# Point-graph attention layers, a grouped state-space scan and a feed-forward block

A Trainium2 kernel in Tile, and a series of changes to it. Each change is traced through the code, then its result is given.

The kernel runs three parts in turn on a residual `xt` held in SBUF. `graph_part` ranks the points of each batch along space-filling curves with TensorE compares, places features by one-hot matmuls, and for eight (group, layer) entries of 43 blocks each computes attention over ten neighbours, with block stages spread over lags 0 to 4 of one loop. While one entry runs, the generator `prep` prepares the next, and neighbour differences rotate through three `DD` and `DX` slots. `scan_part` does projections, convolutions and a masked scan per head, and `ffn_part` a low-rank-adapted feed-forward block. Tile inserts every semaphore from the traced order of reads and writes, and tags with `bufs` slots bound how far the engines run ahead.

## The inputs

The reference program's inputs, by name, type and shape:

~~~text
x: float32 [16, 32, 512]
ctx_4096: float32 [16, 512, 512]
L0_xattn_W_lin1: float32 [64, 256]
L0_xattn_b_lin1: float32 [64]
L0_xattn_W_lin2: float32 [64, 256]
L0_xattn_b_lin2: float32 [64]
L0_xattn_W_conv1: float32 [32, 64]
L0_xattn_W_conv2: float32 [64, 64]
L0_xattn_W_conv3: float32 [32, 128]
L0_attn_norm_w: float32 [512]
L0_attn_in_proj_w: float32 [18560, 512]
L0_attn_conv_w: float32 [10240, 4]
L0_attn_conv_b: float32 [10240]
L0_attn_dt_bias: float32 [128]
L0_attn_A_log: float32 [128]
L0_attn_Dp: float32 [128]
L0_attn_gnorm_w: float32 [8192]
L0_attn_out_proj_w: float32 [512, 8192]
L0_ffn_w1q: float32 [1376, 128]
L0_ffn_a1: float32 [2, 512]
L0_ffn_b1: float32 [1376, 2]
L0_ffn_w3q: float32 [1376, 128]
L0_ffn_a3: float32 [2, 512]
L0_ffn_b3: float32 [1376, 2]
L0_ffn_w2q: float32 [512, 344]
L0_ffn_a2: float32 [2, 1376]
L0_ffn_b2: float32 [512, 2]
~~~

## The kernel

This version passes the check below. Parts that the changes do not touch are left out, as marked.

~~~python
from contextlib import ExitStack
import concourse.bass as bass
import concourse.tile as tile
from concourse import mybir
from concourse.masks import make_identity
from concourse._compat import with_exitstack
F32 = mybir.dt.float32
F16 = mybir.dt.float16
BF16 = mybir.dt.bfloat16
I32 = mybir.dt.int32
AF = mybir.ActivationFunctionType
ALU = mybir.AluOpType
AX = mybir.AxisListType
PSUM = bass.MemoryType.PSUM
DRAM = bass.MemoryType.DRAM
P = 128
B = 16
C = 32
D = 512
NBG = 4
M = 4
K = 10
NG = 12
NGRP = -(-D // NG)
NB = 3
QB = NB * K
NJ = NG // NB
NI = NJ * 4
CB = 3
NCH = -(-NGRP // CB)
CW = CB * NG * K
CN = CB * NG
BITS = 10
EPS = 1e-5
KR = 10
BIG = float(1 << 24)
SM = 1.0 / float(32.0 ** 0.5)
H_M, G_M, SEQ = 128, 8, 32
D_INNER = 8192
NT = D_INNER // P
TG = NT // G_M
HT = 86
NHT = 16
LEAD = 5
PREP = 45
@with_exitstack
def kernel_body(ctx: ExitStack, tc: tile.TileContext, I, out):
    nc = tc.nc
    const = ctx.enter_context(tc.tile_pool(name="const", bufs=1))
    dram = ctx.enter_context(tc.tile_pool(name="dram", bufs=1, space=DRAM))
    id32 = const.tile([P, P], F32, name="id32")
    make_identity(nc, id32)
    ones = const.tile([P, P], F32, name="ones")
    nc.vector.memset(ones, 1.0)
    xt = const.tile([P, NBG, D], F32, name="xt")
    nc.sync.dma_start(out=xt, in_=I["x"].rearrange("(g p) n -> p g n", p=P))
    def rstd_steps(pool, dst, var, k, key):
        t = pool.tile([P, k], F32, tag="rs_t", name=f"rst_{key}")
        nc.vector.tensor_scalar(t, var, EPS, None, ALU.add)
        s = pool.tile([P, k], F32, tag="rs_s", name=f"rss_{key}")
        nc.scalar.activation(s, t, AF.Ln)
        r = pool.tile([P, k], F32, tag="rs_r", name=f"rsr_{key}")
        nc.scalar.activation(r, s, AF.Exp, scale=-0.5)
        yield
        h = pool.tile([P, k], F32, tag="rs_h", name=f"rsh_{key}")
        nc.vector.tensor_tensor(h, r, r, ALU.mult)
        nc.vector.tensor_tensor(h, h, t, ALU.mult)
        nc.vector.tensor_scalar(h, h, -0.5, 1.5, ALU.mult, ALU.add)
        nc.vector.tensor_tensor(dst, r, h, ALU.mult)
    def rstd(*args):
        for _ in rstd_steps(*args):
            pass
    def layernorm_steps(pool, dst, src, key):
        st = pool.tile([P, 6], F32, tag="ln_st", name=f"lnst_{key}")
        nc.vector.bn_stats(st, src)
        mv = pool.tile([P, 2], F32, tag="ln_mv", name=f"lnmv_{key}")
        nc.vector.bn_aggr(mv, st)
        r = pool.tile([P, 1], F32, tag="ln_r", name=f"lnr_{key}")
        yield from rstd_steps(pool, r, mv[:, 1:2], 1, key)
        nc.vector.tensor_scalar(dst, src, mv[:, 0:1], r, ALU.subtract, ALU.mult)
    def layernorm(*args):
        for _ in layernorm_steps(*args):
            pass
    nc.scalar.preload_act_table_set("natural_log_exp_and_others")
    with ExitStack() as cx:
        graph_part(nc, tc, cx, I, dram, id32, ones, xt, layernorm_steps, rstd_steps)
    with ExitStack() as cx:
        scan_part(nc, tc, cx, I, id32, ones, xt, layernorm, rstd)
    with ExitStack() as cx:
        ffn_part(nc, tc, cx, I, id32, xt, layernorm, out)
def node_orders(nc, tc, I, dram, id32):
    own = dram.tile([M * B, KR, D], BF16, name="own")
    others = dram.tile([M * B, KR, D], BF16, name="others")
    with ExitStack() as cx:
        pool = cx.enter_context(tc.tile_pool(name="keys", bufs=1))
        tmp = cx.enter_context(tc.tile_pool(name="keys_tmp", bufs=3))
        ps = cx.enter_context(tc.tile_pool(name="keys_ps", bufs=2, space=PSUM))
        for dst, v, rows in ((own, -1.0, (0, 4)), (others, 1.0, (2, 7))):
            t = pool.tile([M * B, 3, D], BF16, name=f"sign{rows[0]}")
# ... lines 100 to 102 left out
        NX = 3 * B
        X = pool.tile([NX, D], F32, name="X")
        nc.sync.dma_start(out=X, in_=I["coords"])
        mn = pool.tile([NX, 1], F32, name="mn")
        nc.vector.tensor_reduce(mn, X, AX.X, ALU.min)
        mx = pool.tile([NX, 1], F32, name="mx")
        nc.vector.tensor_reduce(mx, X, AX.X, ALU.max)
        rng = pool.tile([NX, 1], F32, name="rng")
        nc.vector.tensor_tensor(rng, mx, mn, ALU.subtract)
        nc.vector.tensor_scalar(rng, rng, 1e-6, None, ALU.add)
        rc = pool.tile([NX, 1], F32, name="rc")
        nc.vector.reciprocal(rc, rng)
        q0 = pool.tile([NX, 1], F32, name="q0")
        nc.vector.tensor_scalar(q0, rc, float(2 ** BITS - 1), None, ALU.mult)
        nrng = pool.tile([NX, 1], F32, name="nrng")
        nc.vector.tensor_scalar(nrng, rng, -1.0, None, ALU.mult)
        top = pool.tile([NX, 1], F32, name="top")
        nc.vector.memset(top, float(2 ** BITS - 1))
        rem = pool.tile([NX, 1], F32, name="rem")
        nc.scalar.activation(rem, q0, AF.Identity, bias=top, scale=nrng)
        scale = pool.tile([NX, 1], F32, name="scale")
        nc.scalar.activation(scale, rem, AF.Identity, bias=q0, scale=rc)
        v = pool.tile([NX, D], F32, name="v")
        nc.vector.tensor_scalar(v, X, mn, scale, ALU.subtract, ALU.mult)
        vi = pool.tile([NX, D], I32, name="vi")
        nc.vector.tensor_copy(vi, v)
        vf = pool.tile([NX, D], F32, name="vf")
        nc.vector.tensor_copy(vf, vi)
        over = pool.tile([NX, D], F32, name="over")
# ... lines 132 to 134 left out
        pt = ps.tile([P, 4, NX], F32, tag="pt", name="pt")
        for c in range(4):
            nc.tensor.transpose(pt[:, c, :], vf[:, c * P:(c + 1) * P], id32[:NX, :NX])
        Q = pool.tile([P, 3, 4, B], I32, name="Q")
        nc.vector.tensor_copy(Q.rearrange("p a c b -> p c a b"), pt.rearrange("p c (a b) -> p c a b", a=3))
        N = 4 * B
        XX = pool.tile([P, 3, M, N], I32, name="XX")
        H = [pool.tile([P, 2, N], I32, name=f"H{i}") for i in range(3)]
# ... lines 143 to 149 left out
        def new(key):
            made.append(tmp.tile([P, 2 * N], I32, tag=key, name=f"{key}_{len(made)}"))
            return made[-1]
        def every_bit(src, k):
            m = new("m")
            nc.vector.tensor_scalar(m, src, 31 - k, 31, ALU.logical_shift_left, ALU.arith_shift_right)
            return m
# ... lines 157 to 174 left out
        t = pool.tile([P, 2 * N], I32, name="gray")
# ... lines 176 to 181 left out
        W = M * N
        xx = XX.rearrange("p i m n -> p (i m n)")
        for s, mask in ((16, 0x030000FF), (8, 0x0300F00F), (4, 0x030C30C3), (2, 0x09249249)):
            sp = tmp.tile([P, 3 * W], I32, tag="sp", name=f"sp{s}", bufs=2)
# ... lines 186 to 188 left out
        key = pool.tile([P, W], I32, name="key")
        nc.vector.scalar_tensor_tensor(key, parts[1], 1, parts[2], ALU.logical_shift_left, ALU.bitwise_or)
        nc.vector.scalar_tensor_tensor(key, parts[0], 2, key, ALU.logical_shift_left, ALU.bitwise_or)
        hi = pool.tile([P, W], I32, name="hi")
        nc.vector.tensor_scalar(hi, key, 15, None, ALU.logical_shift_right)
        idx = pool.tile([P, M, 4, B], I32, name="idx")
        nc.gpsimd.iota(idx, pattern=[[0, M], [P, 4], [0, B]], base=0, channel_multiplier=1)
        lo = pool.tile([P, W], I32, name="lo")
# ... lines 197 to 199 left out
        for nm, src, scale in (("KH", hi, float(1 << 26)), ("KL", lo, 1.0)):
            t = pool.tile([P, 4, M, B], F32, name=nm)
# ... lines 202 to 206 left out
        for nm, src, n, r0 in (("rh", keys[0], 2, 0), ("rl", keys[1], 3, 4)):
            pr = ps.tile([M * B, D], F32, tag="pr", name=f"p{nm}")
# ... lines 209 to 212 left out
            r = pool.tile([M * B, D], F32, name=nm)
            nc.scalar.copy(r, pr)
            for k in range(n):
                t = pool.tile([M * B, D], BF16, name=f"{nm}{k}")
# ... lines 217 to 222 left out
def graph_part(nc, tc, cx, I, dram, id32, ones, xt, layernorm_steps, rstd_steps):
    gc = cx.enter_context(tc.tile_pool(name="gconst", bufs=1))
    own, others = node_orders(nc, tc, I, dram, id32)
    idb = gc.tile([P, P], BF16, name="idb")
    make_identity(nc, idb)
    id30 = gc.tile([P, QB], F32, name="id30")
# ... lines 229 to 231 left out
    smc = gc.tile([P, 1], F32, name="smc")
    nc.vector.tensor_reduce(smc, id30, AX.X, ALU.add)
    nc.vector.tensor_scalar(smc, smc, SM, None, ALU.mult)
    it2 = gc.tile([P, D], F16, name="it2")
    nc.gpsimd.iota(it2, pattern=[[2, D]], base=-(D - 1), channel_multiplier=0, allow_small_or_imprecise_dtypes=True)
    NQ = NG * K
    mL = gc.tile([P, 4, 32], BF16, name="mL")
    mR = gc.tile([P, NI * QB], BF16, name="mR")
# ... lines 240 to 255 left out
    with tc.tile_pool(name="wprep", bufs=1) as wp, tc.tile_pool(name="wprep_ps", bufs=1, space=PSUM) as wps:
        for L, co in ((1, 32), (2, 64)):
            wa = wp.tile([64, P], F32, name=f"wa{L}")
            nc.sync.dma_start(out=wa, in_=I[f"wlA{L}"])
            wc = wp.tile([64, P], F32, name=f"wc{L}")
            nc.sync.dma_start(out=wc, in_=I[f"wlC{L}"])
            wt = wp.tile([64, co], F32, name=f"wt{L}")
            nc.sync.dma_start(out=wt, in_=I[f"wcT{L}"])
            bl = wp.tile([64, 1], F32, name=f"bl{L}")
            nc.sync.dma_start(out=bl, in_=I[f"bl{L}"])
            npair = co // 32
            pw = wps.tile([P, 4, co], F32, tag="pw", name=f"pw{L}")
# ... lines 268 to 272 left out
            wf = wp.tile([P, 4, co], F32, name=f"wf{L}")
            nc.vector.tensor_copy(wf, pw)
            WA = []
            for k in range(3):
                wk3 = gc.tile([P, 4, 4, co], BF16, name=f"WA{L}_{k}")
# ... lines 278 to 284 left out
            pc = wps.tile([P, co], F32, tag="pc", name=f"pc{L}")
# ... lines 286 to 291 left out
            WC = gc.tile([P, npair, P], F32, name=f"WC{L}")
# ... lines 293 to 296 left out
            wt4 = wp.tile([64, P], F32, name=f"wtr{L}")
# ... lines 298 to 300 left out
            pb = wps.tile([P, 1], F32, tag="pb", name=f"pb{L}")
            nc.tensor.matmul(pb, lhsT=wt4, rhs=bl, start=True, stop=True)
            HB = gc.tile([P, 1], F32, name=f"HB{L}")
            nc.vector.tensor_copy(HB, pb)
            layers.append((L, co, npair, WA, WC, HB))
        W3 = gc.tile([P, 4, P], F32, name="W3")
# ... lines 307 to 312 left out
    keep = cx.enter_context(tc.tile_pool(name="gkeep", bufs=1))
    big = cx.enter_context(tc.tile_pool(name="gbig", bufs=1))
    wk = cx.enter_context(tc.tile_pool(name="gwk", bufs=2))
    sm = cx.enter_context(tc.tile_pool(name="gsm", bufs=3))
    ps_s = cx.enter_context(tc.tile_pool(name="gps_s", bufs=2, space=PSUM))
    ps_2 = cx.enter_context(tc.tile_pool(name="gps_2", bufs=2, space=PSUM))
    ps_1 = cx.enter_context(tc.tile_pool(name="gps_1", bufs=1, space=PSUM))
    rank = keep.tile([P, 4, M, B], F32, name="rank")
    DD = [keep.tile([P, 4, CW + 8], F16, name=f"DD{k}") for k in range(3)]
    DX = [keep.tile([P, 4, 4, CW], F16, name=f"DX{k}") for k in range(3)]
    EN = [keep.tile([P, NI, 32], F32, name=f"EN{k}") for k in range(2)]
    for t in (*DD, *DX, *EN):
        nc.gpsimd.memset(t, 0.0)
    F0 = [keep.tile([P, D], F32, name=f"F0_{g}") for g in range(NBG)]
    F1 = [keep.tile([P, D], F32, name=f"F1_{g}") for g in range(NBG)]
    KS = []
    for k in range(2):
        kl = keep.tile([P, M, D], BF16, name=f"kl{k}")
        kr = keep.tile([P, D], BF16, name=f"kr{k}")
        nc.gpsimd.memset(kl, 0.0)
        nc.gpsimd.memset(kr, 1.0)
        KS.append((kl, kr))
    def load_keys(b):
        kl, kr = KS[b % 2]
        for m in range(M):
            nc.sync.dma_start(out=kr[32 * m:32 * m + KR], in_=others[m * B + b])
            nc.sync.dma_start(out=kl[32 * m:32 * m + KR, m], in_=own[m * B + b])
    def compare(b, c, m):
        kl, kr = KS[b % 2]
        t = ps_1.tile([P, D], F32, tag="misc", bufs=2, name=f"kd{b}_{m}_{c}")
        nc.tensor.matmul(t, lhsT=kl[:, m, c * P:(c + 1) * P], rhs=kr, start=True, stop=True)
        sg = wk.tile([P, D], BF16, tag="sgn", name=f"sgn{b}_{m}_{c}", bufs=1)
        nc.scalar.activation(sg, t, AF.Sign, accum_out=rank[:, c, m, b:b + 1])
    ranked = [0]
    def rank_step():
        n = ranked[0]
        if n == 4 * M * B:
            return
        b, k = divmod(n, 4 * M)
        if n == 0:
            load_keys(0)
        compare(b, *divmod(k, M))
        if k == 4 and b + 1 < B:
            load_keys(b + 1)
        ranked[0] += 1
    def prep(g, layer):
        L, co, npair, WA, WC, HB = layers[layer]
        key = f"{L}_{g}"
        src = (F0, F1)[layer][g]
        if layer == 0:
            yield from layernorm_steps(sm, src, xt[:, g], f"g{g}")
        dC = dram.tile([P, D], F32, name=f"dC{key}")
        nc.sync.dma_start(out=dC, in_=src)
        pf = ps_1.tile([P, 4, P], F32, tag="misc", bufs=2, name=f"pf{key}")
        for c in range(4):
            nc.tensor.transpose(pf[:, c], src[:, c * P:(c + 1) * P], id32)
        FT = wk.tile([P, 4, P], F32, tag="FT", name=f"FT{key}", bufs=1)
        nc.scalar.copy(FT, pf)
        yield
        F3 = [wk.tile([P, 4, P], BF16, tag=f"F3_{k}", name=f"F3_{k}{key}", bufs=1) for k in range(3)]
        for k in range(3):
            nc.vector.tensor_copy(F3[k], FT)
            if k < 2:
                nc.vector.tensor_tensor(FT, FT, F3[k], ALU.subtract)
                yield
        c16 = wk.tile([P, D], F16, tag="c16", name=f"c16{key}", bufs=1)
        nc.vector.tensor_copy(c16, src)
        yield
        c32 = wk.tile([P, D], F32, tag="c32", name=f"c32{key}", bufs=1)
        nc.vector.tensor_copy(c32, c16)
        yield
        hc = wk.tile([P, npair, D], F32, tag="hc", name=f"hc{key}")
        for pr in range(npair):
            ph = ps_1.tile([P, D], F32, tag="misc", bufs=2, name=f"ph{key}_{pr}")
# ... lines 387 to 389 left out
        crep = big.tile([P, 4, D], F32, tag="crep", name=f"crep{key}", bufs=2)
        later = []
        def copies():
            for b in range(4):
                for m in range(M):
                    r = 32 * b + 8 * m
                    nc.sync.dma_start(
                        out=crep[r:r + 8], in_=dC[32 * b:32 * b + 32].rearrange("(h c) n -> c h n", h=4)
                    )
        later.append([1, copies])
        def tick():
            for t in list(later):
                t[0] -= 1
                if t[0] <= 0:
                    later.remove(t)
                    t[1]()
        yield
        fs = big.tile([P, 4, D + 4], F32, tag="fs", name=f"fs{key}", bufs=2)
        pend = []
        def place():
            b, c, ohs, pp = pend.pop()
            for m, oh in ohs:
                for k in range(3):
                    nc.tensor.matmul(
                        pp[32 * m:32 * m + 32, :], lhsT=F3[k][:, c, 32 * b:32 * b + 32], rhs=oh,
                        start=(c == 0 and k == 0), stop=(c == 3 and k == 2),
                    )
            if c < 3:
                return
            so = wk.tile([P, D], F32, tag="so", name=f"so{key}_{b}", bufs=2)
            nc.scalar.copy(so, pp)
            dS = dram.tile([P, D], F32, name=f"dS{key}_{b}")
            def store():
                nc.sync.dma_start(out=dS, in_=so)
                later.append([3, spread])
            def spread():
                for m in range(M):
                    r = 32 * b + 8 * m
                    nc.sync.dma_start(
                        out=fs[r:r + 8, :, :D], in_=dS[32 * m:32 * m + 32].rearrange("(h c) n -> c h n", h=4)
                    )
            later.append([2, store])
        for b in range(4):
            while ranked[0] < 4 * M * (4 * g + b + 1):
                yield False
            pp = None
            for c in range(4):
                ohs = []
                for m in range(M):
                    oh = wk.tile([P, D], BF16, tag="oh", name=f"oh{key}_{b}_{m}_{c}", bufs=8)
                    nc.vector.tensor_scalar(
                        oh, it2, rank[:, c, m, 4 * g + b:4 * g + b + 1], None, ALU.is_equal
                    )
                    ohs.append((m, oh))
                    if m == 1:
                        tick()
                        yield
                if pend:
                    place()
                if c == 0:
                    pp = ps_1.tile([P, D], F32, tag="pp", name=f"pp{key}_{b}")
                pend.append((b, c, ohs, pp))
                tick()
                yield
        place()
        while later:
            tick()
            yield
        nc.vector.tensor_copy(fs[:, :, D:], fs[:, :, D - 1:D].to_broadcast([P, 4, 4]))
        made[key] = (fs, crep, hc)
    def differences(at, ch, r, slot):
        fs, crep, _ = made[at]
        d = DD[slot][:, :, :CW].rearrange("p h (n j) -> p h n j", j=K)
        n0, first = ch * CN, ch * CN + r * NG
        n1 = min(first + NG, D)
        half = K // 2
        if first == 0:
            for n in range(half):
                k = n + half + 1
                cen = crep[:, :, n:n + 1]
                nc.gpsimd.tensor_tensor(
                    d[:, :, n, :k], fs[:, :, :k], cen.to_broadcast([P, 4, k]), ALU.subtract
                )
                if k < K:
                    nc.gpsimd.tensor_tensor(
                        d[:, :, n, k:], fs[:, :, k - 1:k].to_broadcast([P, 4, K - k]),
                        cen.to_broadcast([P, 4, K - k]), ALU.subtract,
                    )
        m0 = max(first, half)
        a = fs[:, :, m0 - half:n1 - half]
        win = bass.AP(a.tensor, a.offset, [*a.ap, (1, K)])
        nc.gpsimd.tensor_tensor(
            d[:, :, m0 - n0:n1 - n0], win,
            crep[:, :, m0:n1].unsqueeze(3).to_broadcast([P, 4, n1 - m0, K]), ALU.subtract,
        )
        if n1 == D or r == CB - 1:
            for b in range(4):
                rb = slice(32 * b, 32 * b + 32)
                nc.sync.dma_start(out=DX[slot][rb, :, b], in_=DD[slot][rb, :, :CW])
    tails = []
    live = {}
    state = {}
    def begin(at):
        g, layer = order[at]
        L, co, npair, WA, WC, HB = layers[layer]
        key = keys[at]
        per = 4 // npair
        nst = -(-NGRP // per)
        mxo = wk.tile([P, npair, D], F32, tag="mxo", name=f"mxo{key}")
        stats = wk.tile([P, npair, nst, 6], F32, tag="stats", name=f"stats{key}")
        state[at] = key, co, npair, WA, made[key][2], per, mxo, stats
    def at_piece(at, gi):
        ch, r = divmod(gi, CB)
        return (at * NCH + ch) % 3, r * NQ
    def scores(at, gi):
        slot, c1 = at_piece(at, gi)
        d, dx = DD[slot], DX[slot]
        s = ps_s.tile([P, 512], F32, tag="s", name=f"s{at}_{gi}")[:, :NI * QB]
        nc.tensor.matmul(
            s, lhsT=mL.rearrange("p i q -> p (i q)"), rhs=mR, start=True, stop=False, skip_group_check=True
        )
        for j in range(NJ):
            c0 = c1 + j * QB
            for h in range(4):
                rh = slice(32 * h, 32 * h + 32)
                nc.tensor.matmul(
                    s[rh, j * 4 * QB:(j + 1) * 4 * QB].rearrange("p (b q) -> p b q", b=4),
                    lhsT=d[:, h, c0:c0 + 32], rhs=dx[:, h, :, c0:c0 + QB],
                    start=False, stop=(j == NJ - 1), skip_group_check=True,
                )
        live["s", at, gi] = s
    def greatest(at, gi):
        c = sm.tile([P, NI], BF16, tag="c", name=f"c{at}_{gi}")
        nc.vector.tensor_reduce(
            c, live["s", at, gi].rearrange("p (i q) -> p i q", q=QB), AX.X, ALU.max, negate=True
        )
        live["c", at, gi] = c
    def expo(at, gi):
        s, c = live.pop(("s", at, gi)), live.pop(("c", at, gi))
        nc.tensor.matmul(
            s, lhsT=idb, rhs=c.unsqueeze(2).to_broadcast([P, NI, QB]), start=False, stop=True,
            skip_group_check=True,
        )
        e = sm.tile([P, NI, QB], F32, tag="e1", name=f"e1{at}_{gi}", bufs=3)
        nc.scalar.activation(e, s.rearrange("p (i q) -> p i q", q=QB), AF.Exp, scale=smc)
        live["e1", at, gi] = e
    def sums(at, gi):
        e = live.pop(("e1", at, gi))
        z = sm.tile([P, NI], F32, tag="z", name=f"z{at}_{gi}")
        nc.vector.tensor_reduce(z, e, AX.X, ALU.add)
        live["z", at, gi] = e, z
    def shares(at, gi):
        e, z = live.pop(("z", at, gi))
        rz = sm.tile([P, NI], F32, tag="rz", name=f"rz{at}_{gi}")
        nc.vector.reciprocal(rz, z)
        en = EN[(at * NGRP + gi) % 2]
        nc.gpsimd.tensor_tensor(en[:, :, :QB], e, rz.unsqueeze(2).to_broadcast([P, NI, QB]), ALU.mult)
    def turn(at, gi):
        e = sm.tile([P, NI, 32], F32, tag="e2", name=f"e2{at}_{gi}", bufs=2)
        en = EN[(at * NGRP + gi) % 2]
        nc.vector.transpose(e.rearrange("p i q -> p (i q)"), en.rearrange("p i q -> p (i q)"))
        live["e2", at, gi] = e
    def mapped(at, gi):
        key, co, npair, WA = state[at][:4]
        slot, c1 = at_piece(at, gi)
        d = DD[slot]
        us = sm.tile([P, NJ, 4 * co], F32, tag="us", name=f"us{at}_{gi}", bufs=4)
        u = None
        nj = NJ // npair
        for j in range(NJ):
            c0 = c1 + j * QB
            jj = j % nj
            if jj == 0:
                u = ps_2.tile([P, nj, 4 * co], F32, tag="u", name=f"u{at}_{gi}_{j}")
            for k in range(3):
                for h in range(4):
                    rh = slice(32 * h, 32 * h + 32)
                    nc.tensor.matmul(
                        u[rh, jj], lhsT=d[:, h, c0:c0 + 32], rhs=WA[k][:, h].rearrange("p b o -> p (b o)"),
                        start=(jj == 0 and k == 0), stop=(k == 2), skip_group_check=True,
                    )
            if jj == nj - 1:
                nc.scalar.copy(us[:, j - jj:j + 1], u)
        live["us", at, gi] = us
    def outputs(at, gi):
        key, co, npair, WA, hc, per = state[at][:6]
        us, e = live.pop(("us", at, gi)), live.pop(("e2", at, gi))
        slot = gi % per
        if slot == 0:
            live["h", at] = ps_1.tile([P, npair, per * NQ], F32, tag="h", name=f"h{at}_{gi}")
        h = live["h", at]
        for j in range(NJ):
            for b in range(4):
                pr, r = divmod(b * co, P)
                q0 = slot * NQ + j * QB
                nc.tensor.matmul(
                    h[r:r + co, pr, q0:q0 + QB], lhsT=us[:, j, b * co:(b + 1) * co],
                    rhs=e[:, 4 * j + b, :QB], start=True, stop=True,
                )
        if slot == per - 1 or gi == NGRP - 1:
            live["full", at, gi] = h
    def reduce(at, gi):
        key, co, npair, WA, hc, per, mxo, stats = state[at]
        h = live.pop(("full", at, gi), None)
        if h is None:
            return
        f0 = (gi - gi % per) * NG
        nn = min((gi + 1) * NG, D) - f0
        hs = sm.tile([P, npair, per * NG, K], F32, tag="hs", name=f"hs{at}_{gi}", bufs=1)
        nc.vector.tensor_tensor(
            hs[:, :, :nn], h[:, :, :nn * K].rearrange("p r (n j) -> p r n j", j=K),
            hc[:, :, f0:f0 + nn].unsqueeze(3).to_broadcast([P, npair, nn, K]), ALU.add,
        )
        nc.vector.tensor_reduce(mxo[:, :, f0:f0 + nn], hs[:, :, :nn], AX.X, ALU.max)
# ... lines 604 to 607 left out
    def end(at):
# ... lines 609 to 611 left out
        for pr in range(npair):
            mv = sm.tile([P, 2], F32, tag="mv", name=f"mv{key}_{pr}")
            nc.vector.bn_aggr(mv, stats[:, pr].rearrange("p k s -> p (k s)"))
            r = sm.tile([P, 1], F32, tag="hr", name=f"hr{key}_{pr}")
            yield from rstd_steps(sm, r, mv[:, 1:2], 1, f"h{key}_{pr}")
            dst = F1[g] if layer == 0 else wk.tile([P, D], F32, tag=f"F2_{pr}", name=f"F2_{key}_{pr}", bufs=1)
# ... lines 618 to 621 left out
    def lrelu_norm(dst, src, mean, r, key):
        t = wk.tile([P, D], F32, tag="lr", name=f"lr{key}", bufs=1)
        nc.vector.tensor_scalar(t, src, mean, r, ALU.subtract, ALU.mult)
        yield
        nc.vector.scalar_tensor_tensor(dst, t, 0.2, t, ALU.mult, ALU.max)
        yield
    def finish(g, F2):
        p3 = ps_1.tile([P, D], F32, tag="misc", bufs=2, name=f"p3_{g}")
        for j, f in enumerate((F0[g], F1[g], *F2)):
            nc.tensor.matmul(p3, lhsT=W3[:, j], rhs=f, start=(j == 0), stop=(j == 3))
        h3 = wk.tile([P, D], F32, tag="h3", name=f"h3_{g}", bufs=1)
        nc.scalar.copy(h3, p3)
        yield
        n3 = wk.tile([P, D], F32, tag="n3", name=f"n3_{g}", bufs=1)
        yield from layernorm_steps(sm, n3, h3, f"f{g}")
        yield
        nc.vector.scalar_tensor_tensor(n3, n3, 0.2, n3, ALU.mult, ALU.max)
        nc.vector.tensor_tensor(xt[:, g], xt[:, g], n3, ALU.add)
    made = {}
    order = [(0, 0), (1, 0), (0, 1), (1, 1), (2, 0), (3, 0), (2, 1), (3, 1)]
    keys = [f"{layers[layer][0]}_{g}" for g, layer in order]
    for done in prep(*order[0]):
        if done is False:
            rank_step()
    for gi in range(LEAD):
        differences(keys[0], *divmod(gi, CB), gi // CB)
    def steps(at, gi):
        if tails:
            if next(tails[0], tails) is tails:
                tails.pop()
            return
        if at + 1 >= len(order):
            return
        if at + 1 not in ahead:
            if at > 0 and gi < 4:
                return
            ahead[at + 1] = [prep(*order[at + 1]), PREP]
        a = ahead[at + 1]
        for _ in range(2 if a[1] > NGRP - LEAD - 1 - gi else 1):
            if next(a[0], None) is False:
                break
            a[1] -= 1
    ahead = {}
    blocks = [(at, gi) for at in range(len(order)) for gi in range(NGRP)]
    with tc.manual_schedule():
        for it in range(len(blocks) + 4):
            def do(step, lag):
                if 0 <= it - lag < len(blocks):
                    step(*blocks[it - lag])
            at, gi = blocks[it] if it < len(blocks) else (len(order), 0)
            if gi == 0 and it < len(blocks):
                begin(at)
            do(expo, 1)
            do(turn, 3)
            do(scores, 0)
            do(reduce, 4)
            rank_step()
            do(greatest, 0)
            do(mapped, 0)
            do(sums, 1)
            steps(at, gi)
            do(shares, 1)
            if ranked[0] < 8 * 4 * M:
                rank_step()
            do(outputs, 3)
            if it + LEAD < len(blocks):
                to, g2 = blocks[it + LEAD]
                ch, r = divmod(g2, CB)
                if g2 == 0:
                    for _ in ahead[to][0]:
                        pass
                differences(keys[to], ch, r, (to * NCH + ch) % 3)
        for t in tails:
            for _ in t:
                pass
def scan_part(nc, tc, cx, I, id32, ones, xt, layernorm, rstd):
    sc = cx.enter_context(tc.tile_pool(name="sconst", bufs=1))
    wk = cx.enter_context(tc.tile_pool(name="swk", bufs=2))
    sm = cx.enter_context(tc.tile_pool(name="ssm", bufs=3))
    wpool = cx.enter_context(tc.tile_pool(name="sw", bufs=4))
    ps_p = cx.enter_context(tc.tile_pool(name="sps_p", bufs=2, space=PSUM))
    ps_m = cx.enter_context(tc.tile_pool(name="sps_m", bufs=2, space=PSUM))
    ps_y = cx.enter_context(tc.tile_pool(name="sps_y", bufs=2, space=PSUM))
    ps_o = cx.enter_context(tc.tile_pool(name="sps_o", bufs=2, space=PSUM))
    def load(name, shape):
        t = sc.tile(shape, F32, name=f"t_{name}")
        nc.sync.dma_start(out=t, in_=I[name])
        return t
    nw = load("norm_w", [P, 4])
    cw = load("conv_w", [P, 80, 4])
# ... lines 712 to 714 left out
    def bcast(name):
        t = sc.tile([P, H_M], F32, name=f"t_{name}")
        nc.sync.dma_start(out=t, in_=I[name].partition_broadcast(P))
        return t
    dtb = bcast("dt_bias")
    al = bcast("A_log")
    le = sc.tile([P, P], F32, name="le")
    gt = sc.tile([P, P], F32, name="gt")
    for t, base, cmul, op, b2, c2, s2 in ((le, 0, -1, ALU.is_ge, 0, 1, -32), (gt, 0, 1, ALU.is_gt, 31, -1, 32)):
        nc.gpsimd.memset(t, 1.0)
        nc.gpsimd.affine_select(
# ... lines 726 to 730 left out
    hT = sc.tile([P, 4, D], F32, name="hT")
    u = sc.tile([P, 4, D], F32, name="u")
    for q in range(4):
        layernorm(sm, u[:, q], xt[:, q], f"s{q}")
        nc.gpsimd.tensor_tensor(xt[:, q], xt[:, q], u[:, q], ALU.add)
        sq = wk.tile([P, D], F32, tag="usq", name=f"usq{q}")
        ms = sm.tile([P, 1], F32, tag="ms", name=f"ms{q}")
        nc.scalar.activation(sq, u[:, q], AF.Square, accum_out=ms)
        nc.vector.tensor_scalar(ms, ms, 1.0 / D, None, ALU.mult)
        r = sm.tile([P, 1], F32, tag="msr", name=f"msr{q}")
        rstd(sm, r, ms, 1, f"ms{q}")
        nc.vector.tensor_scalar(u[:, q], u[:, q], r, None, ALU.mult)
    for k in range(4):
        pt = ps_m.tile([P, 4, P], F32, tag="m", name=f"pt{k}")
        for q in range(4):
            nc.tensor.transpose(pt[:, q], u[:, q, k * P:(k + 1) * P], id32)
        nc.vector.tensor_scalar(hT[:, k], pt.rearrange("p q t -> p (q t)"), nw[:, k:k + 1], None, ALU.mult)
    def project(t, tag):
        w = wpool.tile([P, 4, P], F32, tag="win", name=f"win{tag}", bufs=6)
        nc.sync.dma_start(out=w, in_=I["in_proj"][t])
        pp = ps_p.tile([P, D], F32, tag="p", name=f"pp{tag}")
        for k in range(4):
            nc.tensor.matmul(pp, lhsT=w[:, k], rhs=hT[:, k], start=(k == 0), stop=(k == 3))
        return pp
    def convolve(dst, t, tag):
        pp = project(NT + t, f"c{tag}")
        y = wk.tile([P, B, SEQ], F32, tag="cy", name=f"cy{tag}", bufs=3)
        nc.scalar.activation(
            y.rearrange("p b s -> p (b s)"), pp, AF.Identity, bias=cb[:, t:t + 1], scale=cw[:, t, 3:4]
        )
        pv = pp.rearrange("p (b s) -> p b s", b=B)
        for sh in (1, 2, 3):
            nc.vector.scalar_tensor_tensor(
                y[:, :, sh:], pv[:, :, :SEQ - sh], cw[:, t, 3 - sh:4 - sh], y[:, :, sh:], ALU.mult, ALU.add
            )
        nc.scalar.activation(dst, y.rearrange("p b s -> p (b s)"), AF.Silu)
    wdt = wpool.tile([P, 4, P], F32, tag="win", name="wdt", bufs=6)
    nc.sync.dma_start(out=wdt, in_=I["in_proj"][2 * NT + 16])
    pd = ps_m.tile([P, 4, H_M], F32, tag="m", name="pd")
# ... lines 770 to 774 left out
    dt = sc.tile([P, 4, H_M], F32, name="dt")
    dA = sc.tile([P, 4, H_M], F32, name="dA")
    with tc.tile_pool(name="soft", bufs=1) as sp:
        xd = sp.tile([P, 4, H_M], F32, name="xd")
        nc.vector.tensor_tensor(xd, pd, dtb.unsqueeze(1).to_broadcast([P, 4, H_M]), ALU.add)
        ab = sp.tile([P, 4, H_M], F32, name="ab")
        nc.scalar.activation(ab, xd, AF.Abs)
        e = sp.tile([P, 4, H_M], F32, name="e")
        nc.scalar.activation(e, ab, AF.Exp, scale=-1.0)
        s = sp.tile([P, 4, H_M], F32, name="s")
# ... lines 785 to 787 left out
        s2 = sp.tile([P, 4, H_M], F32, name="s2")
        nc.vector.tensor_tensor(s2, s, s, ALU.mult)
        acc = sp.tile([P, 4, H_M], F32, name="acc")
# ... lines 791 to 795 left out
        ea = sp.tile([P, H_M], F32, name="ea")
# ... lines 797 to 800 left out
    CB = sc.tile([P, G_M, 4, P], F32, name="CB")
    with tc.tile_pool(name="bc", bufs=2) as bp:
        for g in range(G_M):
            Bg = bp.tile([P, D], F32, tag="Bg", name=f"Bg{g}")
            convolve(Bg, NT + g, f"B{g}")
            Cg = bp.tile([P, D], F32, tag="Cg", name=f"Cg{g}")
            convolve(Cg, NT + G_M + g, f"C{g}")
            pc = ps_m.tile([P, 4, P], F32, tag="m", name=f"pcb{g}")
# ... lines 809 to 812 left out
    big = cx.enter_context(tc.tile_pool(name="sbig", bufs=2))
    def inner(g):
        gs = big.tile([P, TG, D], F32, tag="gs", name=f"gs{g}")
        hid = big.tile([P, TG, D], F32, tag="hid", name=f"hid{g}")
        for i in range(TG):
            t = g * TG + i
            pg = project(t, f"g{t}")
            nc.scalar.activation(gs[:, i], pg, AF.Silu)
            convolve(hid[:, i], t, f"h{t}")
        return gs, hid
    def mix(g, gs, hid):
        ssq = wk.tile([P, D], F32, tag="ssq", name=f"ssq{g}")
        for i in range(TG):
            t = g * TG + i
            pt = ps_m.tile([P, 4, P], F32, tag="m", name=f"pht{t}")
            for q in range(4):
                nc.tensor.transpose(pt[:, q], hid[:, i, q * P:(q + 1) * P], id32)
            hd = sm.tile([P, 4, 2, 64], F32, tag="hd", name=f"hd{t}")
# ... lines 831 to 834 left out
            py = ps_y.tile([P, 4, P], F32, tag="y", name=f"py{t}")
            for j in range(2):
                h = 2 * t + j
                lw = sm.tile([P, 4, P], F32, tag="lw", name=f"lw{h}")
# ... lines 839 to 842 left out
                pl = ps_m.tile([P, 4, P], F32, tag="m", name=f"pl{h}")
                for q in range(4):
                    nc.tensor.matmul(pl[:, q], lhsT=lw[:, q], rhs=le, start=True, stop=True)
                el = sm.tile([P, 4, P], F32, tag="el", name=f"el{h}")
# ... lines 847 to 857 left out
            else:
                sq = wk.tile([P, D], F32, tag="sq", name=f"sq{t}")
# ... lines 860 to 863 left out
    def close(g, gs, ssq):
        pn = ps_y.tile([P, 4], F32, tag="y", name=f"pn{g}")
        for q in range(4):
            nc.tensor.matmul(pn[:, q:q + 1], lhsT=ssq[:, q * P:(q + 1) * P], rhs=ones[:, 0:1], start=True, stop=True)
        mean = sm.tile([P, 4], F32, tag="gm", name=f"gm{g}")
        nc.vector.tensor_scalar(mean, pn, 1.0 / (TG * P), None, ALU.mult)
        rs = sm.tile([P, 4], F32, tag="gr", name=f"gr{g}")
        rstd(sm, rs, mean, 4, f"gn{g}")
        wo = []
        for i in range(TG):
            w = wpool.tile([P, D], F32, tag="wo", name=f"wo{g}_{i}", bufs=TG + 2)
            nc.sync.dma_start(out=w, in_=I["out_proj"][g * TG + i])
            wo.append(w)
        for q in range(4):
            po = ps_o.tile([P, D], F32, tag="o", name=f"po{g}_{q}")
# ... lines 879 to 889 left out
def ffn_part(nc, tc, cx, I, id32, xt, layernorm, out):
    fc = cx.enter_context(tc.tile_pool(name="fconst", bufs=1))
    wk = cx.enter_context(tc.tile_pool(name="fwk", bufs=2))
    sm = cx.enter_context(tc.tile_pool(name="fsm", bufs=3))
    ps = cx.enter_context(tc.tile_pool(name="fps", bufs=2, space=PSUM))
    ps1 = cx.enter_context(tc.tile_pool(name="fps1", bufs=1, space=PSUM))
    NH = HT * NHT
# ... lines 897 to 900 left out
    ):
        w[name] = fc.tile(shape, F32, name=f"f_{name}")
        nc.sync.dma_start(out=w[name], in_=I[name])
    v = fc.tile([P, 4, D], F32, name="v")
    for q in range(4):
        layernorm(sm, v[:, q], xt[:, q], f"ff{q}")
    vT = fc.tile([P, 4, D], F32, name="vT")
    for k in range(4):
        pt = ps.tile([P, 4, P], F32, tag="t", name=f"fpt{k}")
# ... lines 910 to 912 left out
    vs = fc.tile([P, D], F32, name="vs")
# ... lines 914 to 917 left out
    for n in ("1", "3"):
        pa = ps1.tile([2, D], F32, tag="lo", name=f"pa{n}")
        for k in range(4):
            nc.tensor.matmul(pa, lhsT=w[f"a{n}T"][:, k], rhs=vT[:, k], start=(k == 0), stop=(k == 3))
        low[n] = fc.tile([2, D], F32, name=f"low{n}")
        nc.vector.tensor_scalar(low[n], pa, 0.5, None, ALU.mult)
    gsum = fc.tile([HT, 4, D], F32, name="gsum")
    pa2 = ps1.tile([2, D], F32, tag="lo2", name="pa2")
    for t in range(NHT):
        cols = slice(t * HT, (t + 1) * HT)
        pp = {}
        for n in ("1", "3"):
            pp[n] = ps.tile([HT, D], F32, tag=f"p{n}", name=f"fp{n}_{t}")
            nc.tensor.matmul(pp[n], lhsT=w[f"w{n}T"][:, cols], rhs=vs, start=True, stop=False)
            nc.tensor.matmul(pp[n], lhsT=w[f"b{n}T"][:, cols], rhs=low[n], start=False, stop=True)
        sg = wk.tile([HT, D], F32, tag="sg", name=f"sg{t}")
        nc.scalar.activation(sg, pp["1"], AF.Silu)
        r = t % 4
        gt = gsum[:, r] if t < 4 else wk.tile([HT, D], F32, tag="gt", name=f"gt{t}")
# ... lines 937 to 940 left out
    low2 = fc.tile([2, D], F32, name="low2")
    nc.vector.tensor_scalar(low2, pa2, 0.5, None, ALU.mult)
    for q in range(4):
        tq = slice(q * P, (q + 1) * P)
        po = ps.tile([P, D], F32, tag="t", name=f"fpo{q}")
# ... lines 946 to 948 left out
        o = wk.tile([P, D], F32, tag="fo", name=f"fo{q}")
# ... lines 950 to 982 left out
def kernel(**inputs):
# ... lines 984 to 987 left out
    aps = {
        k: nc.dram_tensor(f"in_{k}", v.shape, mybir.dt.from_np(v.dtype), kind="ExternalInput").ap()
        for k, v in arrays.items()
    }
    out = nc.dram_tensor("out", (B * C, D), F32, kind="ExternalOutput").ap()
# ... lines 993 to 997 left out
~~~

## The check

Each version is built for the chip and then run in the instruction-level simulator with its race detector on. The run must end, and the outputs must be finite and agree with the reference within bounds. A version can fail by a data race (a PSUM bank conflict among them), a semaphore race, a deadlock, NaN or inf, wrong values, a read of memory that it has not written, or a refusal by the build. The simulator fills memory that was never written with NaN and refuses most reads of bytes that still belong to an earlier tile. Tile gives a tile its slot at its first write; tiles of one tag take their slots in the order in which the code first writes them, while other ready work may be reordered; a deadlock over slots is found when the kernel is built.

## Change 1, to the kernel above

This one passes the check and is taken as given; a later change starts from it.

~~~diff
--- before.py
+++ after.py
@@ -645,7 +645,7 @@
             rank_step()
     for gi in range(LEAD):
         differences(keys[0], *divmod(gi, CB), gi // CB)
-    def steps(at, gi):
+    def steps(at, slots):
         if tails:
             if next(tails[0], tails) is tails:
                 tails.pop()
~~~

## Change 2, on top of change 1

This one passes the check and is taken as given; a later change starts from it.

~~~diff
--- before.py
+++ after.py
@@ -679,7 +679,7 @@
             do(greatest, 0)
             do(mapped, 0)
             do(sums, 1)
-            steps(at, gi)
+            steps(at, NGRP - LEAD - 1 - gi)
             do(shares, 1)
             if ranked[0] < 8 * 4 * M:
                 rank_step()
~~~

## Change 3, to the kernel above

~~~diff
--- before.py
+++ after.py
@@ -475,17 +475,16 @@
                         d[:, :, n, k:], fs[:, :, k - 1:k].to_broadcast([P, 4, K - k]),
                         cen.to_broadcast([P, 4, K - k]), ALU.subtract,
                     )
-        m0 = max(first, half)
+        m0 = max(n0, half)
         a = fs[:, :, m0 - half:n1 - half]
         win = bass.AP(a.tensor, a.offset, [*a.ap, (1, K)])
         nc.gpsimd.tensor_tensor(
             d[:, :, m0 - n0:n1 - n0], win,
             crep[:, :, m0:n1].unsqueeze(3).to_broadcast([P, 4, n1 - m0, K]), ALU.subtract,
         )
-        if n1 == D or r == CB - 1:
-            for b in range(4):
-                rb = slice(32 * b, 32 * b + 32)
-                nc.sync.dma_start(out=DX[slot][rb, :, b], in_=DD[slot][rb, :, :CW])
+        for b in range(4):
+            rb = slice(32 * b, 32 * b + 32)
+            nc.sync.dma_start(out=DX[slot][rb, :, b], in_=DD[slot][rb, :, :CW])
     tails = []
     live = {}
     state = {}
~~~

Each call of differences now recomputes its chunk from n0 up to n1 and copies the whole DD slot into DX, not only after the last piece. Two things are to be checked: whether every rewrite of a DD or DX slot leaves intact the values scores and mapped still read there, and whether DX columns copied beyond n1 are written memory and get refreshed before use.

A chunk whose first block is s gets its calls at iterations s - 5, s - 4 and s - 3 (before the loop where that is negative), each after that iteration's `do(scores, 0)` and `do(mapped, 0)`. Its first read is at s. The three rotating slots make the slot's old chunk the one three back, which normally ended at block s - 7. The tightest case is an entry's end, where chunk 14 has one block: the next entry's chunk 0 starts at block 43, its first call falls in iteration 38, and old chunk 12 covers blocks 36 to 38, read earlier in that iteration. Repeated calls subtract the same `fs` and `crep` into the same columns. Nodes below `half` are written when `first == 0`, and `max(n0, half)` leaves them alone.

`nc.gpsimd.memset(t, 0.0)` wrote every `DD` and `DX`, so columns past `n1` hold zeros or an older chunk's values, never unwritten bytes. After the call with `r` = 2 at s - 3 all 360 columns are filled and copied again. Chunk 14 has one call, with `n1 == D`, which copied before too. Tile orders each copy after the writes to `DD` and before `scores`.

Verdict: it passes the check.

Result: the version passed the check.

## Change 4, on top of change 2

~~~diff
--- before.py
+++ after.py
@@ -653,11 +653,9 @@
         if at + 1 >= len(order):
             return
         if at + 1 not in ahead:
-            if at > 0 and gi < 4:
-                return
             ahead[at + 1] = [prep(*order[at + 1]), PREP]
         a = ahead[at + 1]
-        for _ in range(2 if a[1] > NGRP - LEAD - 1 - gi else 1):
+        for _ in range(2 if a[1] > slots else 1):
             if next(a[0], None) is False:
                 break
             a[1] -= 1
~~~

The early return for gi < 4 is removed from steps, so prep for the next entry may start at the first block, and pacing now compares with slots. Two things are to be checked: whether F1[g] is written by end before a layer-1 prep reads it, and whether the hc, crep and fs slots that prep takes are no longer needed by reduce or differences of earlier entries.

`order[2]` is (0, 1), so the prep that runs beside entry 1 has `src` = `F1[0]`. `F1[0]` gets its data in `end` of entry 0, through `dst = F1[g] if layer == 0`, from statistics over all 43 blocks. Block 42 of entry 0 reaches `reduce` by `do(reduce, 4)` in iteration 46, which is `at` = 1, `gi` = 3. At iteration 43, `gi` = 0, `tails` is still empty, and nothing now returns. `ahead[2]` is created, and 45 > 37 gives two steps.

The first step runs `nc.sync.dma_start(out=dC, in_=src)` and the four transposes of `src`. `F1` is not among the tiles `(*DD, *DX, *EN)` that are memset, so no line has written `F1[0]`. Tile orders the later write behind these reads, not the reads behind it.

As for the slots, `differences` last uses `crep` and `fs` of entry 0 in iteration 37. The third `hc` takes the slot that `reduce` reads until 46, but `prep` reaches it only steps after the read at 43. Entry 2 starts from unwritten features.

Verdict: it reads memory that it has not written, or goes out of bounds.

Result: the version read memory that it had not written, or went out of bounds.

~~~text
RuntimeError: Attempt to read data for sbuf tensor F1_0_747 (id: 198) accessed memory that's uninitialized
~~~

## Change 5, on top of change 3

~~~diff
--- before.py
+++ after.py
@@ -41,8 +41,6 @@
 TG = NT // G_M
 HT = 86
 NHT = 16
-LEAD = 5
-PREP = 45
 @with_exitstack
 def kernel_body(ctx: ExitStack, tc: tile.TileContext, I, out):
     nc = tc.nc
@@ -343,23 +341,12 @@
         nc.tensor.matmul(t, lhsT=kl[:, m, c * P:(c + 1) * P], rhs=kr, start=True, stop=True)
         sg = wk.tile([P, D], BF16, tag="sgn", name=f"sgn{b}_{m}_{c}", bufs=1)
         nc.scalar.activation(sg, t, AF.Sign, accum_out=rank[:, c, m, b:b + 1])
-    ranked = [0]
-    def rank_step():
-        n = ranked[0]
-        if n == 4 * M * B:
-            return
-        b, k = divmod(n, 4 * M)
-        if n == 0:
-            load_keys(0)
-        compare(b, *divmod(k, M))
-        if k == 4 and b + 1 < B:
-            load_keys(b + 1)
-        ranked[0] += 1
     def prep(g, layer):
         L, co, npair, WA, WC, HB = layers[layer]
         key = f"{L}_{g}"
         src = (F0, F1)[layer][g]
         if layer == 0:
+            load_keys(4 * g)
             yield from layernorm_steps(sm, src, xt[:, g], f"g{g}")
         dC = dram.tile([P, D], F32, name=f"dC{key}")
         nc.sync.dma_start(out=dC, in_=src)
@@ -430,8 +417,15 @@
                     )
             later.append([2, store])
         for b in range(4):
-            while ranked[0] < 4 * M * (4 * g + b + 1):
-                yield False
+            if layer == 0:
+                for n in range(4 * M):
+                    compare(4 * g + b, *divmod(n, M))
+                    if pend:
+                        place()
+                    if n == 8 and b < 3:
+                        load_keys(4 * g + b + 1)
+                    tick()
+                    yield
             pp = None
             for c in range(4):
                 ohs = []
@@ -447,7 +441,7 @@
                 if pend:
                     place()
                 if c == 0:
-                    pp = ps_1.tile([P, D], F32, tag="pp", name=f"pp{key}_{b}")
+                    pp = ps_1.tile([P, D], F32, tag="misc", bufs=2, name=f"pp{key}_{b}")
                 pend.append((b, c, ohs, pp))
                 tick()
                 yield
@@ -457,13 +451,12 @@
             yield
         nc.vector.tensor_copy(fs[:, :, D:], fs[:, :, D - 1:D].to_broadcast([P, 4, 4]))
         made[key] = (fs, crep, hc)
-    def differences(at, ch, r, slot):
+    def piece(at, ch, slot):
         fs, crep, _ = made[at]
         d = DD[slot][:, :, :CW].rearrange("p h (n j) -> p h n j", j=K)
-        n0, first = ch * CN, ch * CN + r * NG
-        n1 = min(first + NG, D)
+        n0, n1 = ch * CN, min((ch + 1) * CN, D)
         half = K // 2
-        if first == 0:
+        if ch == 0:
             for n in range(half):
                 k = n + half + 1
                 cen = crep[:, :, n:n + 1]
@@ -532,13 +525,10 @@
         e = sm.tile([P, NI, QB], F32, tag="e1", name=f"e1{at}_{gi}", bufs=3)
         nc.scalar.activation(e, s.rearrange("p (i q) -> p i q", q=QB), AF.Exp, scale=smc)
         live["e1", at, gi] = e
-    def sums(at, gi):
+    def weights(at, gi):
         e = live.pop(("e1", at, gi))
         z = sm.tile([P, NI], F32, tag="z", name=f"z{at}_{gi}")
         nc.vector.tensor_reduce(z, e, AX.X, ALU.add)
-        live["z", at, gi] = e, z
-    def shares(at, gi):
-        e, z = live.pop(("z", at, gi))
         rz = sm.tile([P, NI], F32, tag="rz", name=f"rz{at}_{gi}")
         nc.vector.reciprocal(rz, z)
         en = EN[(at * NGRP + gi) % 2]
@@ -575,7 +565,7 @@
         us, e = live.pop(("us", at, gi)), live.pop(("e2", at, gi))
         slot = gi % per
         if slot == 0:
-            live["h", at] = ps_1.tile([P, npair, per * NQ], F32, tag="h", name=f"h{at}_{gi}")
+            live["h", at] = ps_2.tile([P, npair, per * NQ], F32, tag="h", name=f"h{at}_{gi}")
         h = live["h", at]
         for j in range(NJ):
             for b in range(4):
@@ -639,27 +629,23 @@
     made = {}
     order = [(0, 0), (1, 0), (0, 1), (1, 1), (2, 0), (3, 0), (2, 1), (3, 1)]
     keys = [f"{layers[layer][0]}_{g}" for g, layer in order]
-    for done in prep(*order[0]):
-        if done is False:
-            rank_step()
-    for gi in range(LEAD):
-        differences(keys[0], *divmod(gi, CB), gi // CB)
-    def steps(at, gi):
+    for _ in prep(*order[0]):
+        pass
+    for ch in range(2):
+        piece(keys[0], ch, ch)
+    def goes_on(at, part):
         if tails:
             if next(tails[0], tails) is tails:
                 tails.pop()
             return
-        if at + 1 >= len(order):
+        if at + 1 >= len(order) or part <= 0:
             return
         if at + 1 not in ahead:
-            if at > 0 and gi < 4:
-                return
-            ahead[at + 1] = [prep(*order[at + 1]), PREP]
+            ahead[at + 1] = [prep(*order[at + 1]), 0, 113 if order[at + 1][1] == 0 else 47]
         a = ahead[at + 1]
-        for _ in range(2 if a[1] > NGRP - LEAD - 1 - gi else 1):
-            if next(a[0], None) is False:
-                break
-            a[1] -= 1
+        while a[1] < a[2] * part:
+            next(a[0], None)
+            a[1] += 1
     ahead = {}
     blocks = [(at, gi) for at in range(len(order)) for gi in range(NGRP)]
     with tc.manual_schedule():
@@ -670,26 +656,25 @@
             at, gi = blocks[it] if it < len(blocks) else (len(order), 0)
             if gi == 0 and it < len(blocks):
                 begin(at)
+            part = (gi - 6) / (NGRP - 12)
             do(expo, 1)
             do(turn, 3)
             do(scores, 0)
             do(reduce, 4)
-            rank_step()
+            goes_on(at, part)
             do(greatest, 0)
             do(mapped, 0)
-            do(sums, 1)
-            steps(at, gi)
-            do(shares, 1)
-            if ranked[0] < 8 * 4 * M:
-                rank_step()
+            do(weights, 1)
             do(outputs, 3)
-            if it + LEAD < len(blocks):
-                to, g2 = blocks[it + LEAD]
-                ch, r = divmod(g2, CB)
-                if g2 == 0:
-                    for _ in ahead[to][0]:
-                        pass
-                differences(keys[to], ch, r, (to * NCH + ch) % 3)
+            goes_on(at, part + 0.5 / (NGRP - 12))
+            if it < len(blocks) and gi % CB == 0:
+                p = at * NCH + gi // CB + 2
+                to, ch = divmod(p, NCH)
+                if to < len(order):
+                    if ch == 0:
+                        for _ in ahead[to][0]:
+                            pass
+                    piece(keys[to], ch, p % 3)
         for t in tails:
             for _ in t:
                 pass
~~~

Ranking moves from rank_step into prep, differences becomes a per-chunk piece, sums and shares merge into weights, pp moves to misc, h to ps_2, and goes_on replaces steps. Two things are to be checked: whether misc's two slots serve pp beside the tiles of compare and finish within PSUM's eight banks, and whether piece fills each DD and DX slot between its old chunk's last read and its new chunk's first.

`pp` is first written by `place()` for `c` = 0 and copied to `so` by `place()` for `c` = 3. In layer 0 that last call follows the next batch's `compare` with `n` = 0, so `pp` and one `t` are live, and `t` is read by the Sign of its own `compare`. In layer 1 it precedes the next `pp`. `pf` and `ph` come before the first `pp`, and `finish` copies `p3` in the step that fills it. Two slots suffice. Banks are `s` 2, `u` 2, `h` 2 and `misc` 2, the eight of the Trainium skill's PSUM page. `load_keys(4 * g)` and the loads at `n == 8` put each batch's keys in `KS` before its compares.

At the first block of chunk q, after `scores` and `mapped`, `piece` fills chunk q + 2 in the slot of chunk q - 1, last read in the iteration before. Its first read comes six iterations later, or four across entries: chunk 0 is filled at `gi` = 39 and read at block 43. For `ch == 0` the prep is first run to its end.

Verdict: it passes the check.

Result: the version passed the check.

## Change 6, to the kernel above

~~~diff
--- before.py
+++ after.py
@@ -430,8 +430,15 @@
                     )
             later.append([2, store])
         for b in range(4):
-            while ranked[0] < 4 * M * (4 * g + b + 1):
-                yield False
+            if layer == 0:
+                for n in range(4 * M):
+                    compare(4 * g + b, *divmod(n, M))
+                    if pend:
+                        place()
+                    if n == 8 and b < 3:
+                        load_keys(4 * g + b + 1)
+                    tick()
+                    yield
             pp = None
             for c in range(4):
                 ohs = []
@@ -447,7 +454,7 @@
                 if pend:
                     place()
                 if c == 0:
-                    pp = ps_1.tile([P, D], F32, tag="pp", name=f"pp{key}_{b}")
+                    pp = ps_1.tile([P, D], F32, tag="misc", bufs=2, name=f"pp{key}_{b}")
                 pend.append((b, c, ohs, pp))
                 tick()
                 yield
~~~

In layer 0, prep now runs compare for its own batches instead of waiting on ranked, and pp moves to the misc tag; rank_step and its calls stay. Two things are to be checked: whether misc's two slots serve pp beside the other misc tiles, and whether KS[b % 2] holds batch b's keys whenever prep or rank_step runs compare on b.

`pp` lives in `misc` from `place()` for `c` = 0 to the copy after `c` = 3. Each `compare`, from either caller, takes one `misc` tile and reads it with its own Sign, and `p3` is copied in the step that fills it. So `pp` and one other tile are live, and two slots serve.

`load_keys(0)` is called only in `rank_step`. The first `prep` no longer yields False, so `if done is False` never calls it. `compare(0, ...)` therefore reads `KS[0]` as the memsets left it: `kl` is 0.0, every product is equal, and all 512 nodes of batch 0 get one rank. The one-hot rows of entry 0 cannot place them.

In the loop `rank_step` loads batch 0 into `KS[0]` at `it` = 0 and batch 2 at n = 20, `it` = 10. By `it` = 9 `prep(1, 0)` has taken 18 steps, past the seven printed yields before `compare(4, 0, 0)`. That compare reads batch 0's keys, because `load_keys(4)` comes at n = 52, `it` = 26. Batch 4 is placed by other batches' keys.

Verdict: it gives wrong values.

Result: the version gave wrong values.

~~~text
output 0 (16, 32, 512): relative error 2.309e-01 (under 2e-2 is asked for); farthest at (4, 2, 329): 6.169003486633301 for 0.612336277961731
~~~

## Change 7, to the kernel above

~~~diff
--- before.py
+++ after.py
@@ -360,6 +360,7 @@
         key = f"{L}_{g}"
         src = (F0, F1)[layer][g]
         if layer == 0:
+            load_keys(4 * g)
             yield from layernorm_steps(sm, src, xt[:, g], f"g{g}")
         dC = dram.tile([P, D], F32, name=f"dC{key}")
         nc.sync.dma_start(out=dC, in_=src)
@@ -430,8 +431,15 @@
                     )
             later.append([2, store])
         for b in range(4):
-            while ranked[0] < 4 * M * (4 * g + b + 1):
-                yield False
+            if layer == 0:
+                for n in range(4 * M):
+                    compare(4 * g + b, *divmod(n, M))
+                    if pend:
+                        place()
+                    if n == 8 and b < 3:
+                        load_keys(4 * g + b + 1)
+                    tick()
+                    yield
             pp = None
             for c in range(4):
                 ohs = []
@@ -447,7 +455,7 @@
                 if pend:
                     place()
                 if c == 0:
-                    pp = ps_1.tile([P, D], F32, tag="pp", name=f"pp{key}_{b}")
+                    pp = ps_1.tile([P, D], F32, tag="misc", bufs=2, name=f"pp{key}_{b}")
                 pend.append((b, c, ohs, pp))
                 tick()
                 yield
~~~

In layer 0, prep now loads keys with load_keys(4 * g) and runs compare itself, and pp moves to misc, while the main loop still calls rank_step. Two things are to be checked: whether each kl and kr pair in KS keeps one batch's keys until all its compare calls from prep or rank_step are issued, and whether misc's two slots serve pp beside both callers' tiles.

`KS[b % 2]` gives batches 0, 2 and 4 the same pair, and two callers now load it. In iteration 0 the first `rank_step` runs `load_keys(0)` and `compare(0, 0, 0)`. Then `steps` starts `prep(1, 0)`, whose first step runs `load_keys(4)` into `KS[0]`. The second `rank_step` of that iteration runs `compare(0, 0, 1)` on batch 4's keys, and so do the compares up to n = 15 in iteration 7. They overwrite the ranks of batch 0, which the prep of (0, 1) later reads for `oh`.

The harm also runs the other way. `rank_step` reaches n = 20 in iteration 10 and calls `load_keys(2)`. By then `prep(1, 0)` has taken 18 steps, seven of them spent on the printed yields before its compares, so at most 11 of batch 4's 16 compares are issued. The others use batch 2's keys.

`misc` holds: `pp` keeps one slot, and each `compare` frees the other by its own Sign. Tile orders every load and compare as traced, so nothing stops the run, and features are placed in other batches' order.

Verdict: it gives wrong values.

Result: the version gave wrong values.

~~~text
output 0 (16, 32, 512): relative error 2.022e-01 (under 2e-2 is asked for); farthest at (8, 21, 27): -2.437180519104004 for 3.872570514678955
~~~

## Change 8, on top of change 5

~~~diff
--- before.py
+++ after.py
@@ -341,12 +341,23 @@
         nc.tensor.matmul(t, lhsT=kl[:, m, c * P:(c + 1) * P], rhs=kr, start=True, stop=True)
         sg = wk.tile([P, D], BF16, tag="sgn", name=f"sgn{b}_{m}_{c}", bufs=1)
         nc.scalar.activation(sg, t, AF.Sign, accum_out=rank[:, c, m, b:b + 1])
+    ranked = [0]
+    def rank_step():
+        n = ranked[0]
+        if n == 4 * M * B:
+            return
+        b, k = divmod(n, 4 * M)
+        if n == 0:
+            load_keys(0)
+        compare(b, *divmod(k, M))
+        if k == 4 and b + 1 < B:
+            load_keys(b + 1)
+        ranked[0] += 1
     def prep(g, layer):
         L, co, npair, WA, WC, HB = layers[layer]
         key = f"{L}_{g}"
         src = (F0, F1)[layer][g]
         if layer == 0:
-            load_keys(4 * g)
             yield from layernorm_steps(sm, src, xt[:, g], f"g{g}")
         dC = dram.tile([P, D], F32, name=f"dC{key}")
         nc.sync.dma_start(out=dC, in_=src)
~~~

The definitions of ranked and rank_step return to graph_part, and the load_keys(4 * g) call at the start of a layer-0 prep is removed. Two things are to be checked: whether some executed call loads the keys of batch 4 * g into KS[0] before compare reads them, and whether the load_keys(4 * g + b + 1) calls in prep cover every other batch in time.

The version it starts from calls `rank_step` nowhere: its first prep is `for _ in prep(*order[0])` with `pass`, and its loop calls `goes_on`. The diff adds the definition and no call, so the `load_keys(0)` inside never executes. The remaining calls are `load_keys(4 * g + b + 1)` for `b` = 0, 1, 2, which load batches 4g + 1 to 4g + 3. No executed line loads batch 4g.

`compare(4 * g, ...)` still reads `KS[0]`. For `g` = 0 that pair holds its memsets: `kl` is 0.0, all products are equal, and all nodes share one rank. For `g` = 2 the last load of `KS[0]` was batch 6, made at `n == 8` of batch 5, so `rank` for batch 8 orders batch 6's points. `oh` then places batch 8's features in that order, in both layers. The memsets wrote both pairs, so every read finds written bytes.

The other batches hold: each is loaded eight compares before its own first, into a pair whose previous batch has no compare left. Batches 0, 4, 8 and 12 come out wrong.

Verdict: it gives wrong values.

Result: the version gave wrong values.

~~~text
output 0 (16, 32, 512): relative error 1.844e-01 (under 2e-2 is asked for); farthest at (8, 3, 317): 8.498212814331055 for 3.3608899116516113
~~~
